# Hybrid block: chunked state-space scans and mixture-of-experts layers over 1024 tokens

A Trainium2 kernel in raw Bass, and a series of changes to it. Each change is traced through the code, then its result is given.

The kernel normalises 1024 tokens of width 256, transposes them into `vT`, and runs a scan of 32 heads in 16 pairs, an expert layer, a second scan of 64 heads, and a second expert layer; the projections of `vT` and the expert products sum, for each 128-row slice, three TensorE matmuls over high and low float32r parts. Each engine is a `Lane` whose marked instructions raise one semaphore, and a `Mark` is a count on it that other lanes wait for. DMAs are issued from SP, and each stream has its own semaphore raised by 16. Buffers rotate through `Ring` objects: `take` returns the marks that a buffer's previous users appended, and the next writer waits for them. PSUM is split into two double-bank `wide` buffers and four single-bank `work` buffers, and the expert layer reuses the latter four as output accumulators.

## The inputs

The reference program's inputs, by name, type and shape:

~~~text
L0_attn_a_x: float32 [1, 1024, 256]
L0_attn_a_Win: float32 [12320, 256]
L0_attn_a_Wout: float32 [256, 2048]
L0_attn_a_A_log: float32 [32]
L0_attn_a_dt_bias: float32 [32]
L0_attn_a_conv_w_x: float32 [32, 64, 4]
L0_attn_a_conv_w_b: float32 [32, 128, 4]
L0_attn_a_conv_w_c: float32 [32, 128, 4]
L0_attn_b_in_proj_w: float32 [256, 1344]
L0_attn_b_conv_w: float32 [768, 4]
L0_attn_b_conv_b: float32 [768]
L0_attn_b_A_log: float32 [64]
L0_attn_b_D: float32 [64]
L0_attn_b_dt_bias: float32 [64]
L0_attn_b_norm_w: float32 [512]
L0_attn_b_out_proj_w: float32 [512, 256]
L0_ffn_wa: float32 [256, 16]
L0_ffn_rg: float32 [16, 256, 128]
L0_ffn_rgb: float32 [16, 128]
L0_ffn_rw1: float32 [16, 256, 128]
L0_ffn_rb1: float32 [16, 128]
L0_ffn_rw2: float32 [16, 128, 256]
L0_ffn_rb2: float32 [16, 256]
L0_ffn_sg: float32 [2, 256, 128]
L0_ffn_sgb: float32 [2, 128]
L0_ffn_sw1: float32 [2, 256, 128]
L0_ffn_sb1: float32 [2, 128]
L0_ffn_sw2: float32 [2, 128, 256]
L0_ffn_sb2: float32 [2, 256]
~~~

## The kernel

This version passes the check below. Parts that the changes do not touch are left out, as marked.

~~~python
from contextlib import ExitStack
import numpy as np
import concourse.bass as bass
from concourse import mybir
from concourse.alu_op_type import AluOpType as ALU
ACT = mybir.ActivationFunctionType
F32 = mybir.dt.float32
F32R = mybir.dt.float32r
AX_X = mybir.AxisListType.X
P = 128
T, D = 1024, 256
NC = T // P
KD = D // P
TAPS = 4
NS = 128
BANK = 512
HA, PA = 32, 64
PAIRS = HA * PA // P
GROUP = 2
HB, PB = 64, 8
WB = HB * PB
XT = WB // P
QUAD = 32
SUBS = QUAD // PB
E, F, SH = 16, 128, 2
EXPERTS = E + SH
SPLITS = 5
ARENA = 33200
DECAY_FLOOR = -105.0
QUANTUM = 1.5 * 2.0 ** 13
MASKED = -30000.0
class Mark:
    def __init__(self, sem, value):
        self.sem, self.value = sem, value
class Lane:
    def __init__(self, engine, sem):
        self.engine, self.sem, self.count, self.reached = engine, sem, 0, {}
    def wait(self, *marks):
        for m in flat(marks):
            if m.value > self.reached.get(m.sem.name, 0):
                self.engine.wait_ge(m.sem, m.value)
                self.reached[m.sem.name] = m.value
    def do(self, build, *after, mark=True):
        self.wait(*after)
        instruction = build(self.engine)
        if mark:
            instruction.then_inc(self.sem, 1)
            self.count += 1
        return self.last()
    def last(self):
        return Mark(self.sem, self.count)
    def then(self, build, *after):
        return self.do(build, self.last(), *after)
    def copy(self, stream, dst, src, *after):
        self.wait(*after)
        self.engine.dma_start(dst, src).then_inc(stream.sem, 16)
        stream.count += 16
        return Mark(stream.sem, stream.count)
def flat(marks):
    out = []
    for m in marks:
        out += flat(m) if isinstance(m, (list, tuple)) else [m]
    return [m for m in out if m is not None]
class Stream:
    def __init__(self, sem):
        self.sem, self.count = sem, 0
class Ring:
    def __init__(self, buffers):
        self.buffers, self.users, self.n = buffers, [[] for _ in buffers], 0
    def take(self):
        i = self.n % len(self.buffers)
        self.n += 1
        before, self.users[i] = self.users[i], []
        return self.buffers[i], before, self.users[i]
def spread(ap, n):
    return ap.unsqueeze(len(ap.shape)).to_broadcast([*ap.shape, n])
def hybrid_block(nc, io):
    with ExitStack() as ctx:
        def sb(name, shape, dtype=F32):
            return ctx.enter_context(nc.sbuf_tensor(name, shape, dtype))
        def sem(name):
            return ctx.enter_context(nc.semaphore(name))
        PE, AC, DV, PO, SP = (Lane(engine, sem(f"{name}_done")) for name, engine in (
# ... lines 84 to 95 left out
        eps_rstd = sb("eps_rstd", [P, NC])
        bcast = [sb(f"bcast{i}", [P, T])[:, :] for i in range(4)]
        split = sb("split", [P, SPLITS, 2, KD, P], F32R)
        split_down = sb("split_down", [P, 3, 2, D], F32R)
        split_hid = sb("split_hid", [P, 2, 2, BANK], F32R)
        narrow = sb("narrow", [P, 2, KD, HB], F32R)
        arena = sb("arena", [P, ARENA])
        psum = ctx.enter_context(nc.psum_tensor("psum", [P, 8 * BANK], F32))
        wide = Ring([psum[:, 2 * i * BANK:(2 * i + 2) * BANK] for i in range(2)])
        work = Ring([psum[:, i * BANK:(i + 1) * BANK] for i in range(4, 8)])
        scratch_a = nc.dram_tensor("scratch_a", [HA, T], F32).ap()
        scratch_b = nc.dram_tensor("scratch_b", [HB, T], F32).ap()
        scratch_e = [nc.dram_tensor(f"scratch_e{i}", [E, T], F32).ap() for i in range(2)]
        streams = {}
        def stream(name):
            if name not in streams:
                streams[name] = Stream(sem(f"dma_{name}"))
            return streams[name]
        bcast_ring = Ring(list(range(len(bcast))))
        def load_rows(row, *after):
            i, before, users = bcast_ring.take()
            m = SP.copy(stream(f"bcast{i}"), bcast[i], row.to_broadcast([P, T]), before, *after)
            return bcast[i], m, users
        def join():
            marks = [L.last() for L in (PE, AC, DV, PO)] + [Mark(s.sem, s.count) for s in streams.values()]
            for L in (PE, AC, DV, PO, SP):
                L.wait(marks)
        m_x = [SP.copy(stream(f"x{c}"), x[:, c, :], io["x"][c * P:(c + 1) * P, :]) for c in range(NC)]
        m_ident = SP.copy(stream("ident"), ident[:, :], io["ident"])
        m_tri = SP.copy(stream("tri"), tri[:, :], io["tri"])
        m_rev = SP.copy(stream("rev"), revidx[:, :], io["revidx"].to_broadcast([P, E]))
        m_ones = PO.do(lambda e: e.memset(ones[:, :], 1.0))
        m_half = PO.do(lambda e: e.memset(neghalf[:, :], -0.5))
        def layer_norm(m_in, before):
            done = []
            for c in range(NC):
                m = DV.do(lambda e, c=c: e.bn_stats(bn6[:, c, :], x[:, c, :]), m_in[c], before)
                m = DV.do(lambda e, c=c: e.bn_aggr(bn2[:, c, :], bn6[:, c, :]), m)
                m = PO.do(lambda e, c=c: e.tensor_scalar(eps_rstd[:, c:c + 1], bn2[:, c, 1:2], 1e-5, None, ALU.add), m)
                m = PO.do(lambda e, c=c: e.tensor_tensor(rstd[:, c:c + 1], eps_rstd[:, c:c + 1],
                                                         neghalf[:, 0:1], ALU.pow), m, m_half)
                m_v = DV.do(lambda e, c=c: e.tensor_scalar(v[:, c, :], x[:, c, :], bn2[:, c, 0:1], rstd[:, c:c + 1],
                                                           ALU.subtract, ALU.mult), m)
                if c % 2 == 0:
                    bank, free, users = work.take()
                for k in range(KD):
                    o = bank[:, ((c % 2) * KD + k) * P:((c % 2) * KD + k + 1) * P]
                    m = PE.do(lambda e, c=c, k=k, o=o: e.transpose(o, v[:, c, k * P:(k + 1) * P], ident[:, :]),
                              m_v, m_ident, free)
                if c % 2 == 1:
                    src = bank.rearrange("p (c k t) -> p c k t", c=2, k=KD)
                    hi, lo = (vT[:, i, :, (c - 1) * P:(c + 1) * P].rearrange("p k (c t) -> p c k t", c=2) for i in range(2))
                    for q in range(2):
                        m_hi = AC.do(lambda e: e.copy(hi[:, q], src[:, q]), m, before)
                    for q in range(2):
                        m = DV.do(lambda e: e.tensor_tensor(lo[:, q], src[:, q], hi[:, q].bitcast(F32), ALU.subtract),
                                  m_hi, before)
                    users.append(m)
                    done += [m]
            return [m_v], done
        def softplus(raw, n, dst, tmp, m):
            pos, e_, u, l = (tmp[i][:, 0:n] for i in range(4))
            DV.then(lambda e: e.tensor_scalar(pos, raw, 0.0, None, ALU.max), m)
            m = DV.then(lambda e: e.scalar_tensor_tensor(out=e_, in0=pos, scalar=-2.0, in1=raw, op0=ALU.mult, op1=ALU.add))
            m = AC.do(lambda e: e.activation(e_, e_, ACT.Exp), m)
            m = DV.do(lambda e: e.tensor_scalar(u, e_, 1.0, None, ALU.add), m)
            m_l = AC.do(lambda e: e.activation(l, u, ACT.Ln), m)
            DV.then(lambda e: e.scalar_tensor_tensor(out=e_, in0=u, scalar=-1.0, in1=e_, op0=ALU.add, op1=ALU.subtract))
            DV.then(lambda e: e.tensor_tensor(pos, pos, l, ALU.add), m_l)
            DV.then(lambda e: e.reciprocal(u, u), m_l)
            DV.then(lambda e: e.tensor_tensor(u, u, e_, ALU.mult))
            return DV.then(lambda e: e.tensor_tensor(dst, pos, u, ALU.subtract))
        def split_narrow(w, m_w, width):
            hi, lo = narrow[:, 0, :, 0:width], narrow[:, 1, :, 0:width]
            m = DV.do(lambda e: e.tensor_copy(hi, w), m_w, PE.last())
            return DV.do(lambda e: e.tensor_tensor(lo, w, hi.bitcast(F32), ALU.subtract), m)
        PRODUCTS = ((0, 0), (1, 0), (0, 1))
        def project_narrow(width, m_w, m_vT):
            bank, free, users = work.take()
            for c in range(NC):
                for n, (k, (i, j)) in enumerate((k, p) for k in range(KD) for p in PRODUCTS):
                    m = PE.do(lambda e: e.matmul(bank[:, c * width:(c + 1) * width], vT[:, j, k, c * P:(c + 1) * P],
                                                 narrow[:, i, k, 0:width], start=(n == 0), stop=(n == 3 * KD - 1)),
                              m_vT[c // 2], m_w, free, mark=(c == NC - 1))
            return bank, m, users
        def decays(H, raw, m_raw, a_log, m_alog, scratch, small, skip=None, m_skip=None):
            n = H * NC
            f = {}
            for i, name in enumerate(("dt", "t0", "t1", "t2", "t3", "hi", "lo", "cumhi", "cumlo", "tothi",
                                      "totlo", "wd", "dec")):
                f[name] = small[:, i, :]
            m = softplus(raw, n, f["dt"], [small[:, i, :] for i in range(1, 5)], m_raw)
            a = f["t0"]
            m_ea = AC.do(lambda e: e.activation(a_log, a_log, ACT.Exp), m_alog)
            DV.then(lambda e: e.scalar_tensor_tensor(out=a.rearrange("p (h c) -> p h c", c=NC),
                                                     in0=f["dt"].rearrange("p (h c) -> p h c", c=NC), scalar=-1.0,
                                                     in1=spread(a_log, NC), op0=ALU.mult, op1=ALU.mult), m_ea)
            DV.then(lambda e: e.tensor_scalar(a, a, DECAY_FLOOR, None, ALU.max))
            DV.then(lambda e: e.tensor_scalar(f["hi"], a, QUANTUM, None, ALU.add))
            DV.then(lambda e: e.tensor_scalar(f["hi"], f["hi"], QUANTUM, None, ALU.subtract))
            m = DV.then(lambda e: e.tensor_tensor(f["lo"], a, f["hi"], ALU.subtract))
            for lhs, m_lhs, src, dst in ((tri, m_tri, "hi", "cumhi"), (tri, m_tri, "lo", "cumlo"),
                                         (ones, m_ones, "hi", "tothi"), (ones, m_ones, "lo", "totlo")):
                bank, free, users = work.take()
                mp = PE.do(lambda e, lhs=lhs, src=src, bank=bank: e.matmul(bank[:, 0:n], lhs[:, :], f[src],
                                                                           start=True, stop=True), m, m_lhs, free)
                m_c = DV.do(lambda e, dst=dst, bank=bank: e.tensor_copy(f[dst], bank[:, 0:n]), mp)
                users.append(m_c)
                if dst == "cumhi":
                    bank, free, users = work.take()
                    for q in range(n // P):
                        mp = PE.do(lambda e, q=q, bank=bank: e.transpose(
                            bank[:, q * P:(q + 1) * P], f["cumhi"][:, q * P:(q + 1) * P], ident[:, :]), m_c, m_ident, free)
                    rows = f["t1"]
                    m_r = DV.do(lambda e, bank=bank: e.tensor_copy(rows, bank[:, 0:n]), mp)
                    users.append(m_r)
                    m_scr = SP.copy(stream("scratch"), scratch.rearrange("(q g) (c t) -> (g c) q t", q=n // P, c=NC),
                                    rows.rearrange("p (q t) -> p q t", t=P), m_r)
            AC.do(lambda e: e.activation(f["t2"], f["cumlo"], ACT.Exp), DV.last())
            m = AC.do(lambda e: e.activation(f["t3"], f["cumlo"], ACT.Exp, scale=-1.0))
            f["elo"], f["ehi"] = f["t2"], f["t0"]
            if skip is not None:
                f["skip"] = f["lo"]
                DV.then(lambda e: e.tensor_tensor(f["skip"].rearrange("p (h c) -> p h c", c=NC),
                                                  f["t3"].rearrange("p (h c) -> p h c", c=NC), spread(skip, NC),
                                                  ALU.mult), m, m_skip)
            m_dtl = DV.then(lambda e: e.tensor_tensor(f["t3"], f["t3"], f["dt"], ALU.mult), m)
            f["dtl"] = f["t3"]
            AC.do(lambda e: e.activation(f["ehi"], f["cumhi"], ACT.Exp))
            DV.then(lambda e: e.tensor_tensor(f["wd"], f["tothi"], f["cumhi"], ALU.subtract))
            DV.then(lambda e: e.tensor_tensor(f["wd"], f["wd"], f["totlo"], ALU.add))
            m = DV.then(lambda e: e.tensor_tensor(f["dec"], f["tothi"], f["totlo"], ALU.add))
            AC.do(lambda e: e.activation(f["wd"], f["wd"], ACT.Exp), m)
            m = AC.do(lambda e: e.activation(f["dec"], f["dec"], ACT.Exp))
            return f, [m, m_dtl], m_scr
        def conv(tile_out, bank, m_pe, w, m_w, free, users, marks, bias=None):
            m = AC.do(lambda e: e.activation(tile_out, bank, ACT.Identity, scale=w[:, TAPS - 1:TAPS],
                                             bias=0.0 if bias is None else bias), m_pe, m_w, free)
            late_silu()
            for s in range(1, TAPS):
                yield
                m = DV.do(lambda e, s=s: e.scalar_tensor_tensor(
                    out=tile_out[:, s:T], in0=bank[:, 0:T - s], scalar=w[:, TAPS - 1 - s:TAPS - s],
                    in1=tile_out[:, s:T], op0=ALU.mult, op1=ALU.add), m, m_w)
            users.append(m)
            yield
            silus.append((tile_out, m, marks))
        silus = []
        def late_silu():
            for tile_out, m, marks in silus:
                marks.append(AC.do(lambda e: e.activation(tile_out, tile_out, ACT.Silu), m))
            silus.clear()
        split_ring = Ring([split[:, i] for i in range(SPLITS)])
        def split_tile(raw, m_raw):
            w, free, users = split_ring.take()
            m = AC.do(lambda e: e.copy(w[:, 0], raw), m_raw, free)
            m = PO.do(lambda e: e.tensor_tensor(w[:, 1], raw, w[:, 0].bitcast(F32), ALU.subtract), m, free)
            return w, m, users
        def product(bank, w, half, m_w, m_vT, free):
            for n, (k, (i, j)) in enumerate((k, p) for k in range(KD) for p in PRODUCTS):
                m = PE.do(lambda e: e.matmul(bank, w[:, i, k, :], vT[:, j, k, half * BANK:(half + 1) * BANK],
                                             start=(n == 0), stop=(n == 3 * KD - 1)),
                          m_w, m_vT, free, mark=(n == 3 * KD - 1))
            return m
        def project(w, m_w, w_users, m_vT):
            bank, free, users = wide.take()
            for half in range(2):
                m = product(bank[:, half * BANK:(half + 1) * BANK], w, half, m_w, m_vT, free)
            w_users.append(m)
            return bank, m, users
        class Arena:
            def __init__(self):
                self.at = 0
            def __call__(self, n):
                self.at += n
                assert self.at <= ARENA, self.at
                return arena[:, self.at - n:self.at]
        A = Arena()
        TILES = 6
        CONV = TILES - 1
        w_ring = Ring([A(KD * TILES * P).rearrange("p (k i m) -> p k i m", k=KD, i=TILES) for _ in range(2)])
        cv_ring = Ring([A(CONV * T).rearrange("p (i t) -> p i t", i=CONV) for _ in range(2)])
        z_ring = Ring([A(T) for _ in range(3)])
        cw = A(PAIRS * 5 * TAPS).rearrange("p (j i k) -> p j i k", i=5, k=TAPS)
        wdt = A(KD * HA).rearrange("p (k h) -> p k h", k=KD)
        dtb, alog = A(HA), A(HA)
        raw_a = A(HA * NC)
        small_a = A(13 * HA * NC).rearrange("p (i n) -> p i n", i=13)
        u_ring = Ring([(A(T).rearrange("p (c m) -> p c m", c=NC), A(T).rearrange("p (c m) -> p c m", c=NC))])
        bt_ring = Ring([A(T) for _ in range(2)])
        st_ring = Ring([A(NC * PA).rearrange("p (c m) -> p c m", c=NC) for _ in range(2)])
        y_ring = Ring([A(T).rearrange("p (c m) -> p c m", c=NC) for _ in range(2)])
        y2 = v[:, 0:NC // 2, :].rearrange("p c d -> p (c d)")
        elo2 = A(HA * NC)
        gated = Ring([A(GROUP * T).rearrange("p (g t) -> p g t", g=GROUP) for _ in range(2)])
        wout_ring = Ring([A(GROUP * D).rearrange("p (g d) -> p g d", g=GROUP) for _ in range(2)])
        nrm = [A(2 * NC) for _ in range(2)]
        m_cw = SP.copy(stream("cw"), cw, io["conv_a"])
        m_wdt = SP.copy(stream("wdt"), wdt, io["wdt_a"])
        m_dtb = SP.copy(stream("dtb"), dtb, io["dtb_a"].to_broadcast([P, HA]))
        m_alog = SP.copy(stream("alog"), alog, io["alog_a"].to_broadcast([P, HA]))
        wq = {}
        def load_pair(j):
            w, before, users = w_ring.take()
            wq[j] = (w, SP.copy(stream(f"wa{j % 2}"), w, io["w_a"][j], before), users)
        load_pair(0)
        load_pair(1)
        m_zero = [PO.do(lambda e, b=b: e.memset(b[:, 0, :], 0.0)) for b in st_ring.buffers]
        _, m_vT = layer_norm(m_x, None)
        def project_dt(wdt, m_wdt, H, bias, m_bias, raw):
            m = split_narrow(wdt, m_wdt, H)
            bank, m, users = project_narrow(H, m, m_vT)
            m = DV.do(lambda e: e.tensor_tensor(raw.rearrange("p (h c) -> p h c", c=NC),
                                                bank[:, 0:H * NC].rearrange("p (c h) -> p h c", c=NC),
                                                spread(bias, NC), ALU.add), m, m_bias)
            users.append(m)
            return m
        m = project_dt(wdt, m_wdt, HA, dtb, m_dtb, raw_a)
        fa, m_fa, m_scr = decays(HA, raw_a, m, alog, m_alog, scratch_a, small_a)
        m = DV.then(lambda e: e.tensor_tensor(elo2, fa["elo"], fa["elo"], ALU.mult), m_fa)
        m_fa = [m_fa, DV.then(lambda e: e.tensor_scalar(elo2, elo2, 1.0 / PA, None, ALU.mult))]
        def fac(name, h):
            return fa[name][:, h * NC:(h + 1) * NC]
        conv_out, z_out, rows, heads_y, group = {}, {}, {}, {}, {}
        split_a = {}
        def split_weights(j, i):
            for n in range(len(split_a), min(j * TILES + i + SPLITS - 1, PAIRS * TILES)):
                jj, ii = n // TILES, n % TILES
                w, m_w, users = wq[jj]
                split_a[n] = split_tile(w[:, :, ii, :], m_w)
                if ii == TILES - 1:
                    users.append(split_a[n][1])
                    if jj + 2 < PAIRS:
                        load_pair(jj + 2)
            return split_a[j * TILES + i]
        def project_pair(j):
            out, free, users = cv_ring.take()
            zt, z_free, z_users = z_ring.take()
            marks = []
            conv_out[j] = (out, marks, users)
            for i in range(CONV):
                bank, m, b_users = project(*split_weights(j, i), m_vT)
                yield from conv(out[:, i, :], bank, m, cw[:, j, i, :], m_cw, free, b_users, marks)
                yield
            bank, m, b_users = project(*split_weights(j, CONV), m_vT)
            yield
            m = AC.do(lambda e: e.activation(zt, bank, ACT.Silu), m, z_free)
            b_users.append(m)
            z_out[j] = (zt, m, z_users)
            late_silu()
            yield
        PROJECT_STEPS = 5 * CONV + 2
        def load_decays(j):
            for h in (2 * j, 2 * j + 1):
                rows[h] = load_rows(scratch_a[h:h + 1, :], m_scr)
        def exponents_head(h):
            buf, m, users = rows[h]
            r3 = buf.rearrange("p (c t) -> p c t", t=P)
            m = PO.do(lambda e: e.tensor_tensor(r3, r3, spread(fac("cumhi", h), P), ALU.subtract), m, m_fa)
            m = PO.do(lambda e: e.affine_select(out=r3, in_=r3, compare_op=ALU.is_ge, fill=MASKED, base=0,
                                                pattern=[[0, NC], [1, P]], channel_multiplier=-1), m)
            rows[h] = (buf, m, users)
        def decay_pair(j):
            for h in (2 * j, 2 * j + 1):
                buf, m, users = rows[h]
                rows[h] = (buf, AC.do(lambda e: e.activation(buf, buf, ACT.Exp), m), users)
        def unit(columns, n, after, evacuate):
            bank, free, users = work.take()
            for i in range(n):
                m = PE.do(columns(bank, i), after, free, mark=(i == n - 1))
            m = evacuate(bank, m)
            users.append(m)
            return m
        def transposes(src):
            return lambda bank, i: lambda e: e.transpose(bank[:, i * P:(i + 1) * P], src(i), ident[:, :])
        def chunk(ap, c):
            return ap[:, c * P:(c + 1) * P]
        def scan_pair(j):
# ... lines 374 to 376 left out
            def scale_u(q):
                cs = slice(4 * q, 4 * q + 4)
                def evacuate(bank, m):
                    src = bank.rearrange("p (c m) -> p c m", c=4)
                    for g in range(2):
                        sl = slice(g * PA, (g + 1) * PA)
                        m = DV.do(lambda e: e.tensor_tensor(U[:, cs, sl], src[:, :, sl],
                                                            spread(fac("dtl", 2 * j + g)[:, cs], PA), ALU.mult),
                                  m, m_fa, u_free)
                    return m
# ... lines 387 to 394 left out
            def turn_b(g, q):
                s = head[g]
                if q == 0:
                    s["bt"], s["bt_free"], s["bt_users"] = bt_ring.take()
                    s["m_bt"] = []
                s["m_bt"].append(unit(
                    transposes(lambda i: chunk(out[:, 1 + g, :], 4 * q + i)), 4, [m_cv[1 + g], m_ident],
                    lambda bank, m: AC.do(lambda e: e.copy(s["bt"][:, q * BANK:(q + 1) * BANK], bank), m, s["bt_free"])))
            def mix(g, q):
                s = head[g]
                buf, m_e, _ = rows[2 * j + g]
                half = buf[:, q * BANK:(q + 1) * BANK]
                s.setdefault("m_m", []).append(unit(
                    lambda bank, i: lambda e: e.matmul(chunk(bank, i), chunk(out[:, 1 + g, :], 4 * q + i),
                                                       chunk(out[:, 3 + g, :], 4 * q + i), start=True, stop=True),
                    4, [m_cv[1 + g], m_cv[3 + g]],
                    lambda bank, m: DV.do(lambda e: e.tensor_tensor(half, bank, half, ALU.mult), m, m_e)))
# ... lines 412 to 537 left out
                def products(bank, i):
                    c, g = 2 * q + i // GROUP, i % GROUP
                    return lambda e: e.matmul(bank[:, (c % 2) * D:(c % 2 + 1) * D], gt[:, g, c * P:(c + 1) * P],
                                              wo[:, g, :], start=(g == 0), stop=(g == GROUP - 1))
# ... lines 542 to 549 left out
        SCAN_STEPS = 25
        def interleave(first, n_first, second, n_second):
            done = [0, 0]
            live = [first, second]
            while any(live):
                rate = [done[0] / n_first if live[0] else 9e9, done[1] / n_second if live[1] else 9e9]
                i = 0 if rate[0] <= rate[1] else 1
                if next(live[i], live) is live:
                    live[i] = None
                done[i] += 1
        def pair_steps(j):
            if j + 1 < PAIRS:
                load_decays(j + 1)
            for n, _ in enumerate(scan_pair(j)):
                if n in (9, 13) and j + 1 < PAIRS:
                    exponents_head(2 * (j + 1) + (n == 13))
                if n == 18 and j + 1 < PAIRS:
                    decay_pair(j + 1)
                yield
# ... lines 569 to 583 left out
        def experts(n, m_in):
            G = Arena()
# ... lines 586 to 599 left out
            def load_expert(p):
                i = order[p]
                w, before, users = wg_ring.take()
                got = []
                for part, name in zip(w, ("wg", "wu", "wd")):
                    m = SP.copy(stream(f"{name}{p % 4}"), part, io[name][i], before)
                    got.append(m)
                wq[i] = (w, got, users)
# ... lines 608 to 620 left out
            def by_chunk(ap):
                return ap.rearrange("p e c -> p c e")
            def over_e(ap):
                return ap.unsqueeze(1).to_broadcast([P, E, NC])
            def first_best(src, best, onehot):
                DV.then(lambda e: e.tensor_reduce(best, by_chunk(src), AX_X, ALU.max))
                DV.then(lambda e: e.tensor_tensor(key, src, over_e(best), ALU.is_equal))
                DV.then(lambda e: e.tensor_tensor(by_chunk(key), by_chunk(key),
                                                  revidx[:, :].unsqueeze(1).to_broadcast([P, NC, E]), ALU.mult), m_rev)
                DV.then(lambda e: e.tensor_reduce(km, by_chunk(key), AX_X, ALU.max))
                DV.then(lambda e: e.tensor_tensor(onehot, key, over_e(km), ALU.is_equal))
# ... lines 632 to 639 left out
            m = DV.then(lambda e: e.tensor_tensor(comb, comb, over_e(den), ALU.mult))
            bank, free, users = work.take()
            m = PE.do(lambda e: e.transpose(bank[:, 0:P], comb.rearrange("p e c -> p (e c)"), ident[:, :]), m, free)
            m = DV.do(lambda e: e.tensor_copy(c2.rearrange("p e c -> p (e c)"), bank[:, 0:P]), m)
            users.append(m)
# ... lines 645 to 647 left out
            m_cT = SP.copy(stream("combT"), combT[0:E, :], scratch_e[n], m, m_scr)
            m_res = PO.do(lambda e: e.tensor_tensor(x[:, :, :], x[:, :, :], v[:, :, :], ALU.add), m_v)
            banks = [psum[:, i * BANK:(i + 1) * BANK] for i in range(8)]
            out_free = flat([work.users[i] for i in range(4)])
            up = Ring([(psum[:, 0:BANK], psum[:, BANK:2 * BANK]), (psum[:, 2 * BANK:3 * BANK], psum[:, 3 * BANK:4 * BANK])])
            up.users = [list(wide.users[0]), list(wide.users[1])]
            hidden, rowsof = {}, {}
            split_e, split_d = [], {}
            def split_up(i):
                p = order.index(i)
                while len(split_e) < min(p + 2, EXPERTS):
                    (wg, wu, wd), m_w, users = wq[order[len(split_e)]]
                    split_e.append((split_tile(wg, m_w), split_tile(wu, m_w)))
                    w2, free, users2 = down_ring.take()
                    m = AC.do(lambda e: e.copy(w2[:, 0], wd), m_w, free)
                    m = PO.do(lambda e: e.tensor_tensor(w2[:, 1], wd, w2[:, 0].bitcast(F32), ALU.subtract), m, free)
                    users.append(m)
                    split_d[order[len(split_e) - 1]] = (w2, m, users2)
                return split_e[p]
            def up_half(i, half):
                (bg, bu), free, users = up.take()
                for bank, (w, m_w, w_users) in zip((bg, bu), split_up(i)):
                    m = product(bank, w, half, m_w, m_vT, free)
                    if half == 1:
                        w_users.append(m)
                gate, g_free, g_users = gate_ring.take()
                hid, h_free, h_users = hid_ring.take()
                m_g = AC.do(lambda e: e.activation(gate, bg, ACT.Gelu, bias=gb[:, i:i + 1]), m, m_gb, g_free)
                if i < E:
                    rb, m_rb, rb_users = rowsof[i]
                    m_g = PO.do(lambda e: e.tensor_tensor(gate, gate, rb[:, half * BANK:(half + 1) * BANK], ALU.mult),
                                m_g, m_rb)
                    rb_users.append(m_g)
                m = DV.do(lambda e: e.scalar_tensor_tensor(out=hid, in0=bu, scalar=ub[:, i:i + 1], in1=gate,
                                                           op0=ALU.add, op1=ALU.mult), m, m_g, m_ub, h_free)
                users += [m, m_g]
                g_users.append(m)
                hidden[i, half] = (hid, m, h_users)
            def split_hidden(i, half):
                hid, m, h_users = hidden[i, half]
                hid2, free2, h2_users = hid2_ring.take()
                m = DV.do(lambda e: e.tensor_copy(hid2[:, 0], hid), m, free2)
                m = DV.do(lambda e: e.tensor_tensor(hid2[:, 1], hid, hid2[:, 0].bitcast(F32), ALU.subtract), m, free2)
                h_users.append(m)
                hidden[i, half] = (hid2, m, h2_users)
            def out_cols(c):
                return psum[:, 4 * BANK + c * D:4 * BANK + (c + 1) * D]
            def down_half(i, half):
                w2, m_w, w_users = split_d[i]
                hid2, m_h, h_users = hidden.pop((i, half))
                for c in range(4 * half, 4 * half + 4):
                    for n, (iw, ih) in enumerate(PRODUCTS):
                        m = PE.do(lambda e: e.matmul(out_cols(c), hid2[:, ih, (c % 4) * P:(c % 4 + 1) * P], w2[:, iw],
                                                     start=False, stop=(i == order[-1] and n == 2), skip_group_check=True),
                                  m_h, m_w, mark=(c % 4 == 3 and n == 2))
                h_users.append(m)
                if half == 1:
                    w_users.append(m)
                return m
            steps = [(i, half) for i in order for half in range(2)]
            for s, (i, half) in enumerate(steps):
                if half == 0:
                    p = order.index(i)
                    for nxt in order[p:p + 3]:
                        if nxt < E and nxt not in rowsof:
                            rowsof[nxt] = load_rows(scratch_e[n][nxt:nxt + 1, :], m_scr)
                up_half(i, half)
                if s == 2:
                    for c in range(NC):
                        PE.do(lambda e, c=c: e.matmul(out_cols(c), combT[0:EXPERTS, c * P:(c + 1) * P],
                                                      b2w[0:EXPERTS, :], start=(c % 2 == 0), stop=False,
                                                      skip_group_check=True), m_cT, m_b2, out_free)
                if s >= 2:
                    down_half(*steps[s - 2])
                split_hidden(i, half)
                if s >= 3 and s % 2 == 1 and s // 2 + 3 < len(order):
                    load_expert(s // 2 + 3)
            m_last = [down_half(*s) for s in steps[-2:]]
            m_out = []
            for q in range(4):
                m = DV.do(lambda e, q=q: e.tensor_tensor(
                    x[:, 2 * q:2 * q + 2, :], banks[4 + q].rearrange("p (c d) -> p c d", c=2),
                    x[:, 2 * q:2 * q + 2, :], ALU.add), m_last[q // 2], m_res)
                m_out += [m, m]
            join()
            return m_out
        m_x1 = experts(0, m_xa)
        B = Arena()
        w_ring = Ring([B(KD * P).rearrange("p (k m) -> p k m", k=KD) for _ in range(3)])
        cw = B(6 * TAPS).rearrange("p (i k) -> p i k", k=TAPS)
        cb, nw = B(6), B(XT)
        wdt = B(KD * HB).rearrange("p (k h) -> p k h", k=KD)
        dtb, alog, dskip = B(HB), B(HB), B(HB)
        xt = B(XT * T).rearrange("p (i t) -> p i t", i=XT)
# ... lines 742 to 744 left out
        Bt, Ct, Bs = (early[:, i * T:(i + 1) * T] for i in range(3))
        ud_ring = Ring([early[:, 3 * T + i * WB:3 * T + (i + 1) * WB] for i in range(2)])
        G, intra = B(T), B(T)
        U = B(NC * WB).rearrange("p (c m) -> p c m", c=NC)
        y = B(NC * WB).rearrange("p (c m) -> p c m", c=NC)
        st_ring = Ring([B(WB) for _ in range(2)])
        wout = B(XT * D).rearrange("p (i d) -> p i d", i=XT)
        ssq, rms = B(NC), B(NC)
        small_b = B(13 * HB * NC).rearrange("p (i n) -> p i n", i=13)
        raw_b = y.rearrange("p c m -> p (c m)")[:, 0:HB * NC]
        m_cw = SP.copy(stream("cw"), cw, io["conv_b"])
        m_cb = SP.copy(stream("cb"), cb, io["convbias_b"])
        m_nw = SP.copy(stream("nw"), nw, io["norm_b"])
# ... lines 758 to 761 left out
        m_wout = SP.copy(stream("wo"), wout, io["wout_b"])
        m_cw = DV.do(lambda e: e.tensor_scalar(cw, cw, 0.5, None, ALU.mult), m_cw)
        _, m_vT = layer_norm(m_x1, None)
        def project_b(i):
            while len(split_b) < min(i + 3, 6 + XT):
                n = len(split_b)
                w, before, users = w_ring.take()
                m_w = SP.copy(stream(f"wb{n % 3}"), w, io["w_b"][n], before)
                split_b.append(split_tile(w, m_w))
                users.append(split_b[-1][1])
            return project(*split_b[i], m_vT)
# ... lines 773 to 807 left out
        def per_head(name, c):
            return spread(fb[name].rearrange("p (h c) -> p h c", c=NC)[:, :, c], PB)
        def heads(ap):
            return ap.rearrange("p (h m) -> p h m", m=PB)
# ... lines 812 to 865 left out
        AHEAD = len(bcast) - 4
        ON_POOL, OF = 8, 16
        by_turn = [16 * i + SUBS * j + s for i in range(XT) for s in range(SUBS) for j in range(4)]
        def load_head(h):
            rows[h] = load_rows(scratch_b[h:h + 1, :], m_scr)
# ... lines 871 to 883 left out
        def decay_head(h):
            buf, m, users = rows[h]
            rows[h] = (buf, AC.do(lambda e: e.activation(buf, buf, ACT.Exp), m), users)
# ... lines 887 to 895 left out
        def pad(i):
            cs = slice(i * P, (i + 1) * P)
            src = U[:, :, cs].rearrange("p c (j s m) -> p c j s m", j=4, m=PB)
            for s in range(SUBS):
                m = AC.do(lambda e: e.copy(u_padded[:, :, :, s, s * PB:(s + 1) * PB], src[:, :, :, s, :]),
                          m_pad, m_u, pad_users)
            return m
# ... lines 903 to 993 left out
def kernel(**inputs):
# ... lines 995 to 997 left out
    def k_major(w):
        return w.reshape(KD, P, -1).transpose(1, 0, 2)
# ... lines 1000 to 1014 left out
    def up(routed, shared):
        return np.concatenate([routed, shared]).reshape(EXPERTS, KD, P, F).transpose(0, 2, 1, 3)
# ... lines 1017 to 1046 left out
    io = {n: nc.dram_tensor(f"in_{n}", t.shape, F32, kind="ExternalInput").ap() for n, t in arrays.items()}
    io["out"] = nc.dram_tensor("out", (T, D), F32, kind="ExternalOutput").ap()
# ... lines 1049 to 1052 left out
~~~

## The check

Each version is built for the chip and then run in the instruction-level simulator with its race detector on. The run must end, and the outputs must be finite and agree with the reference within bounds. A version can fail by a data race (a PSUM bank conflict among them), a semaphore race, a deadlock, NaN or inf, wrong values, a read of memory that it has not written, or a refusal by the build. The simulator fills memory that was never written with NaN and refuses most reads of bytes that still belong to an earlier tile.

## Change 1, to the kernel above

~~~diff
--- before.py
+++ after.py
@@ -682,9 +682,6 @@
                                                            op0=ALU.add, op1=ALU.mult), m, m_g, m_ub, h_free)
                 users += [m, m_g]
                 g_users.append(m)
-                hidden[i, half] = (hid, m, h_users)
-            def split_hidden(i, half):
-                hid, m, h_users = hidden[i, half]
                 hid2, free2, h2_users = hid2_ring.take()
                 m = DV.do(lambda e: e.tensor_copy(hid2[:, 0], hid), m, free2)
                 m = DV.do(lambda e: e.tensor_tensor(hid2[:, 1], hid, hid2[:, 0].bitcast(F32), ALU.subtract), m, free2)
@@ -719,7 +716,6 @@
                                                       skip_group_check=True), m_cT, m_b2, out_free)
                 if s >= 2:
                     down_half(*steps[s - 2])
-                split_hidden(i, half)
                 if s >= 3 and s % 2 == 1 and s // 2 + 3 < len(order):
                     load_expert(s // 2 + 3)
             m_last = [down_half(*s) for s in steps[-2:]]
~~~

The change folds `split_hidden` into `up_half`, so each step issues the `hid2` split before, rather than after, that step's `down_half(*steps[s - 2])`. Two things are to be checked: whether each write into a `hid2_ring` buffer waits for the matmuls that last read that buffer, and whether each `hid_ring` buffer is rewritten only after both split instructions have read it.

`split_hid` is `[P, 2, 2, BANK]`, and one buffer fills `hid2[:, 0]` and `hid2[:, 1]` with 512 columns each, so there is room for two buffers and step 2 takes the buffer of step 0. `take` returns the marks appended so far and installs a fresh list. The readers are the 12 matmuls of `down_half`, whose mark arrives by `h_users.append(m)`.

In step 2, `up_half` takes that buffer before `down_half(*steps[s - 2])` is issued for step 0. `free2` is empty, so `tensor_copy(hid2[:, 0], hid)` waits only for the DVE mark of `hid`, which reaches PE only through step 2's own `product` matmuls. The 12 readers stand behind those on PE, and `m_h` and `m_w` make them wait for step 0's split and the split of `w2`, not for this write. Nothing orders write and reads, and the late append lands in a discarded list: a data race.

In `hid_ring`, the second split follows the first through `m`, and its mark is appended to `h_users`. The next `scalar_tensor_tensor` into that buffer waits for it, so this place holds.

Verdict: it fails with a data race.

Result: the version failed with a data race.

~~~text
RaceCondition: Single-core race (core 0)
WRITE(split_hid) without proper synchronization with prior op READ(split_hid) which is PE instruction #2965, but this WRITE is only synchronized with PE instructions through #2955.
Prior Instruction I-7116 :  PE Matmult out=[dt.float32@psum_set+2048:[[4096, 128], [1, 256]]] in=[dt.float32r@split_down_set+256:[[1536, 128], [1, 256]], dt.float32r@split_hid_set:[[2048, 128], [1, 128]]] start_tensor_calc=False stop_tensor_calc=False tile_size=(128, 128) tile_position=(0, 0) 
Current Instruction I-7101 : DVE TensorCopy wait:S[dve_done]>=857 out=[dt.float32r@split_hid_set:[[2048, 128], [1, 512]]] in=[dt.float32@arena_set+6628:[[33200, 128], [1, 512]]]  update:S[dve_done]++1
~~~

## Change 2, to the kernel above

~~~diff
--- before.py
+++ after.py
@@ -228,16 +228,28 @@
             AC.do(lambda e: e.activation(f["wd"], f["wd"], ACT.Exp), m)
             m = AC.do(lambda e: e.activation(f["dec"], f["dec"], ACT.Exp))
             return f, [m, m_dtl], m_scr
-        def conv(tile_out, bank, m_pe, w, m_w, free, users, marks, bias=None):
-            m = AC.do(lambda e: e.activation(tile_out, bank, ACT.Identity, scale=w[:, TAPS - 1:TAPS],
-                                             bias=0.0 if bias is None else bias), m_pe, m_w, free)
+        def conv(tile_out, bank, m_pe, w, m_w, free, users, marks, bias=None, spare=None):
+            for half in range(2):
+                hs = slice(half * BANK, (half + 1) * BANK)
+                m = AC.do(lambda e: e.activation(tile_out[:, hs], bank[:, hs], ACT.Identity, scale=w[:, TAPS - 1:TAPS],
+                                                 bias=0.0 if bias is None else bias), m_pe[half], m_w, free)
+            if spare is not None:
+                term, term_free, term_users = spare.take()
+                far = TAPS - 1
+                m_term = AC.do(lambda e: e.activation(term[:, far:T], bank[:, 0:T - far], ACT.Identity, scale=w[:, 0:1], bias=0.0),
+                               m_pe, term_free)
+                users.append(m_term)
             late_silu()
-            for s in range(1, TAPS):
+            for s in range(1, TAPS if spare is None else TAPS - 1):
                 yield
                 m = DV.do(lambda e, s=s: e.scalar_tensor_tensor(
                     out=tile_out[:, s:T], in0=bank[:, 0:T - s], scalar=w[:, TAPS - 1 - s:TAPS - s],
                     in1=tile_out[:, s:T], op0=ALU.mult, op1=ALU.add), m, m_w)
             users.append(m)
+            if spare is not None:
+                m = PO.do(lambda e: e.tensor_tensor(tile_out[:, far:T], tile_out[:, far:T], term[:, far:T], ALU.add),
+                          m, m_term)
+                term_users.append(m)
             yield
             silus.append((tile_out, m, marks))
         silus = []
@@ -259,8 +271,7 @@
             return m
         def project(w, m_w, w_users, m_vT):
             bank, free, users = wide.take()
-            for half in range(2):
-                m = product(bank[:, half * BANK:(half + 1) * BANK], w, half, m_w, m_vT, free)
+            m = [product(bank[:, half * BANK:(half + 1) * BANK], w, half, m_w, m_vT, free) for half in range(2)]
             w_users.append(m)
             return bank, m, users
         class Arena:
@@ -286,6 +297,8 @@
         st_ring = Ring([A(NC * PA).rearrange("p (c m) -> p c m", c=NC) for _ in range(2)])
         y_ring = Ring([A(T).rearrange("p (c m) -> p c m", c=NC) for _ in range(2)])
         y2 = v[:, 0:NC // 2, :].rearrange("p c d -> p (c d)")
+        term_ring = Ring([v[:, NC // 2:NC, :].rearrange("p c d -> p (c d)")])
+        LIGHT = (1, 2, 3)
         elo2 = A(HA * NC)
         gated = Ring([A(GROUP * T).rearrange("p (g t) -> p g t", g=GROUP) for _ in range(2)])
         wout_ring = Ring([A(GROUP * D).rearrange("p (g d) -> p g d", g=GROUP) for _ in range(2)])
@@ -335,7 +348,8 @@
             conv_out[j] = (out, marks, users)
             for i in range(CONV):
                 bank, m, b_users = project(*split_weights(j, i), m_vT)
-                yield from conv(out[:, i, :], bank, m, cw[:, j, i, :], m_cw, free, b_users, marks)
+                yield from conv(out[:, i, :], bank, m, cw[:, j, i, :], m_cw, free, b_users, marks,
+                                spare=term_ring if i in LIGHT else None)
                 yield
             bank, m, b_users = project(*split_weights(j, CONV), m_vT)
             yield
~~~

The change evacuates `conv` by halves and, for `LIGHT` tiles, computes the farthest tap on ScalarE into `term` and adds it on GpSimd. Two things are to be checked: whether the half of `v` behind `term_ring` holds nothing live while `term` is in use, and whether the accesses to `bank` and `tile_out` by the three engines are ordered as PSUM and the later Silu require.

`y2` covers chunks 0 to 3 of `v` and `term_ring` chunks 4 to 7, 1024 columns each. Before the expert layer, the printed readers of the latter are `layer_norm`'s transposes; `m_term` waits for `m_pe`, whose matmuls waited for `m_vT`, the DVE evacuations of those transposes. The GpSimd add enters `term_users` before the next `conv` takes the single buffer. This half of `v` is free when written.

For a `LIGHT` tile ScalarE issues two Identity reads of `bank` and then the `m_term` read of `bank[:, 0:T - far]`. If the second Identity has mark n, `m_term` has n + 1. `m` is not reassigned, so the first DVE tap waits for n and reads `bank[:, 0:T - s]`, 1023 columns, while the 1021-column ScalarE read may still run.

Both span the same two banks on all 128 partitions. The Trainium skill's PSUM page states that two engines on one bank and quadrant collide, reads against reads included. The add waits for `m_term` and Silu for the add, so `tile_out` is ordered; the PSUM reads are not.

Verdict: it fails with a data race.

Result: the version failed with a data race.

~~~text
PsumBankConflict: PSUM bank conflict (core 0): DVE READ(psum) and the earlier Activation READ(psum) both use PSUM bank 2, partitions 0-31, and nothing orders them: the earlier instruction is Activation instruction #28 and engine DVE is only synchronized with Activation instructions through #27. Two engines may not access one 2048-byte PSUM bank within the same 32-partition quadrant at the same time, reads included and whether or not their bytes overlap (here partitions 0-127 on Activation and 0-127 on DVE): the bank is one single-ported RAM per partition and the hardware does not arbitrate. On trn2 the NEFF runs to completion and NRT reports TRAINIUM_NC_ERROR_TYPE_PSUM_COLLISION (NRT_EXEC_COMPLETED_WITH_ERR, code 1004), a colliding read can return corrupted data and a colliding Activation or DVE write is mostly dropped; measured for every pairing of a PE write, an Activation read or write and a DVE read or write in one block, clean across quadrants and across banks. Order the two with a semaphore wait, or put them on different banks. (neuron-cc's scheduler fences such pairs, in a pass concourse does not run; Tile serializes the accesses to each PSUM bank.)
[cut]
~~~

## Change 3, to the kernel above

~~~diff
--- before.py
+++ after.py
@@ -695,11 +695,13 @@
             def down_half(i, half):
                 w2, m_w, w_users = split_d[i]
                 hid2, m_h, h_users = hidden.pop((i, half))
+                first = i == order[0]
                 for c in range(4 * half, 4 * half + 4):
                     for n, (iw, ih) in enumerate(PRODUCTS):
                         m = PE.do(lambda e: e.matmul(out_cols(c), hid2[:, ih, (c % 4) * P:(c % 4 + 1) * P], w2[:, iw],
-                                                     start=False, stop=(i == order[-1] and n == 2), skip_group_check=True),
-                                  m_h, m_w, mark=(c % 4 == 3 and n == 2))
+                                                     start=(first and c % 2 == 0 and n == 0),
+                                                     stop=(i == order[-1] and n == 2), skip_group_check=True),
+                                  m_h, m_w, work.users if first else None, mark=(c % 4 == 3 and n == 2))
                 h_users.append(m)
                 if half == 1:
                     w_users.append(m)
~~~

The change makes the first expert's `down_half` matmuls set `start` once per bank and wait on `work.users`. Two things are to be checked: whether those matmuls wait for every earlier reader of the `work` banks, and whether each bank behind `out_cols` ends with every contribution summed, the `combT` by `b2w` product included.

`work.users` is a list of four lists, and `flat` opens it into marks. The printed lines between `out_free` and `down_half` take no `work` bank, so these are the marks already in `out_free`. The eight `combT` matmuls, earlier on the same PE queue, waited for them. The added wait is satisfied, and this place holds.

`out_cols(c)` is 256 columns wide, so chunks 2q and 2q + 1 share one 512-column bank. At `s == 2` the `combT` by `b2w` matmuls fill all eight chunks, with `start=(c % 2 == 0)`. Then `down_half` runs for `order[0]`: chunks 0 to 3 in that step, chunks 4 to 7 in the next.

Its matmul at even `c` and `n == 0` now has `start` true. By the Trainium skill's PSUM page this overwrites the output and clears the written bits of the whole bank. The even chunk's bias product is replaced at once. The odd chunk's first matmul, with `start` false, meets clear bits and overwrites too. All four banks lose the `combT` by `b2w` term, and the sums are wrong.

Verdict: it gives wrong values.

Result: the version gave wrong values.

~~~text
output 0 (1, 1024, 256): relative error 1.174e-01 (under 2e-2 is asked for); farthest at (0, 747, 49): -8.429506301879883 for 16.13820457458496
~~~

## Change 4, to the kernel above

~~~diff
--- before.py
+++ after.py
@@ -140,18 +140,14 @@
                     bank, free, users = work.take()
                 for k in range(KD):
                     o = bank[:, ((c % 2) * KD + k) * P:((c % 2) * KD + k + 1) * P]
-                    m = PE.do(lambda e, c=c, k=k, o=o: e.transpose(o, v[:, c, k * P:(k + 1) * P], ident[:, :]),
-                              m_v, m_ident, free)
+                    m = PE.do(lambda e: e.transpose(o, v[:, c, k * P:(k + 1) * P], ident[:, :]), m_v, m_ident, free)
                 if c % 2 == 1:
-                    src = bank.rearrange("p (c k t) -> p c k t", c=2, k=KD)
-                    hi, lo = (vT[:, i, :, (c - 1) * P:(c + 1) * P].rearrange("p k (c t) -> p c k t", c=2) for i in range(2))
-                    for q in range(2):
-                        m_hi = AC.do(lambda e: e.copy(hi[:, q], src[:, q]), m, before)
-                    for q in range(2):
-                        m = DV.do(lambda e: e.tensor_tensor(lo[:, q], src[:, q], hi[:, q].bitcast(F32), ALU.subtract),
-                                  m_hi, before)
+                    src = bank.rearrange("p (c k t) -> p k c t", c=2, k=KD)
+                    hi, lo = (vT[:, i, :, (c - 1) * P:(c + 1) * P].rearrange("p k (c t) -> p k c t", c=2) for i in range(2))
+                    m_hi = AC.do(lambda e: e.copy(hi, src), m, before)
+                    m = DV.do(lambda e: e.tensor_tensor(lo, src, hi.bitcast(F32), ALU.subtract), m_hi, before)
                     users.append(m)
-                    done += [m]
+                    done.append(m)
             return [m_v], done
         def softplus(raw, n, dst, tmp, m):
             pos, e_, u, l = (tmp[i][:, 0:n] for i in range(4))
@@ -171,13 +167,25 @@
             return DV.do(lambda e: e.tensor_tensor(lo, w, hi.bitcast(F32), ALU.subtract), m)
         PRODUCTS = ((0, 0), (1, 0), (0, 1))
         def project_narrow(width, m_w, m_vT):
+            i_rows, rows_free, rows_users = bcast_ring.take()
+            rows = bcast[i_rows][0:width, :]
+            for half in range(2):
+                bank, free, users = work.take()
+                for n, (k, (i, j)) in enumerate((k, p) for k in range(KD) for p in PRODUCTS):
+                    m = PE.do(lambda e: e.matmul(bank[0:width, :], narrow[:, i, k, 0:width],
+                                                 vT[:, j, k, half * BANK:(half + 1) * BANK],
+                                                 start=(n == 0), stop=(n == 3 * KD - 1)),
+                              of_half(m_vT, half), m_w, free, mark=(n == 3 * KD - 1))
+                m = AC.do(lambda e: e.copy(rows[:, half * BANK:(half + 1) * BANK], bank[0:width, :]), m, rows_free)
+                users.append(m)
             bank, free, users = work.take()
             for c in range(NC):
-                for n, (k, (i, j)) in enumerate((k, p) for k in range(KD) for p in PRODUCTS):
-                    m = PE.do(lambda e: e.matmul(bank[:, c * width:(c + 1) * width], vT[:, j, k, c * P:(c + 1) * P],
-                                                 narrow[:, i, k, 0:width], start=(n == 0), stop=(n == 3 * KD - 1)),
-                              m_vT[c // 2], m_w, free, mark=(c == NC - 1))
-            return bank, m, users
+                m_t = PE.do(lambda e: e.transpose(bank[:, c * width:(c + 1) * width], rows[:, c * P:(c + 1) * P],
+                                                  ident[0:width, 0:width]), m, m_ident, free)
+            rows_users.append(m_t)
+            return bank, m_t, users
+        def of_half(m_vT, half):
+            return m_vT[half * NC // 4:(half + 1) * NC // 4]
         def decays(H, raw, m_raw, a_log, m_alog, scratch, small, skip=None, m_skip=None):
             n = H * NC
             f = {}
@@ -229,8 +237,10 @@
             m = AC.do(lambda e: e.activation(f["dec"], f["dec"], ACT.Exp))
             return f, [m, m_dtl], m_scr
         def conv(tile_out, bank, m_pe, w, m_w, free, users, marks, bias=None):
-            m = AC.do(lambda e: e.activation(tile_out, bank, ACT.Identity, scale=w[:, TAPS - 1:TAPS],
-                                             bias=0.0 if bias is None else bias), m_pe, m_w, free)
+            for half in range(2):
+                hs = slice(half * BANK, (half + 1) * BANK)
+                m = AC.do(lambda e: e.activation(tile_out[:, hs], bank[:, hs], ACT.Identity, scale=w[:, TAPS - 1:TAPS],
+                                                 bias=0.0 if bias is None else bias), m_pe[half], m_w, free)
             late_silu()
             for s in range(1, TAPS):
                 yield
@@ -259,8 +269,7 @@
             return m
         def project(w, m_w, w_users, m_vT):
             bank, free, users = wide.take()
-            for half in range(2):
-                m = product(bank[:, half * BANK:(half + 1) * BANK], w, half, m_w, m_vT, free)
+            m = [product(bank[:, half * BANK:(half + 1) * BANK], w, half, m_w, m_vT, free) for half in range(2)]
             w_users.append(m)
             return bank, m, users
         class Arena:
~~~

The change merges the paired `vT` evacuations, computes `project_narrow` as rows in a `bcast` buffer transposed back, and gives `conv` one mark per half. Two things are to be checked: whether the permuted `src` view matches `hi` and `lo` element for element in a form the instructions accept, and whether the `bcast_ring` buffer behind `rows` is exclusively held until the transposes have read it.

In `bank`, block k of chunk c starts at column c * 256 + k * 128, so `src` as "p k c t" has counts 2, 2, 128 and steps 128, 256, 1. `hi` and `lo` have the same counts, with c stepping 128 tokens inside row k of `vT`, so equal indices name the same token and feature. The Trainium skill's page on DVE scalar operands gives `s3s3d3_tt` three 3-D patterns, and only `src` lies in PSUM; `pad` already gives a ScalarE copy three free dimensions. ScalarE waits for the transposes, DVE for `m_hi`, and the next taker for DVE. The view holds.

Both ScalarE copies into `rows` wait for `rows_free`. The eight transposes wait for the second copy's count, which includes the first. `rows_users.append(m_t)` hands the last transpose to the next `take`, and `load_rows` passes it as `before` to its DMA. The buffer is held.

`of_half` gives `m_vT[0:2]` and `m_vT[2:4]`, the marks of chunks 0 to 3 and 4 to 7, exactly the 512 columns read. `conv` indexes the two-element list that `project` returns, so each activation waits for the matmuls of the one bank that it reads, and `flat` opens the list for the z Silu.

Verdict: it passes the check.

Result: the version passed the check.
